# Own-semaphore waits on the Vector and Scalar lines, and per-half placement of the layer-1 token-shift buffers, in a two-layer raw-semaphore kernel

A Trainium2 kernel in raw Bass for eight cores, reviewed for correctness before it was run.

## The reference

~~~python
import numpy as np
import jax
import jax.numpy as jnp
def _softmax(x, axis=-1):
    return jax.nn.softmax(x, axis=axis)
def _gelu(x):
    return jax.nn.gelu(x, approximate=True)
def _silu(x):
    return jax.nn.silu(x)
def _sigmoid(x):
    return jax.nn.sigmoid(x)
def _layernorm(x, axis=-1, eps=1e-5):
    m = jnp.mean(x, axis=axis, keepdims=True)
    v = jnp.var(x, axis=axis, keepdims=True)
    return (x - m) / jnp.sqrt(v + eps)
def _scatter_add(tgt, idx, src, axis=0):
    return tgt.at[idx].add(src)
def _segment_sum(src, seg, n):
    return jax.ops.segment_sum(src, seg, n)
kernel_name = 'mk_recurrent_d2_jaxref_1024_f71ae9'
def setup_inputs(seed: int = 0):
    np.random.seed(seed)
    _w = jnp.asarray
    def _L0_attn_setup():
        import jax, jax.numpy as jnp
        import numpy as np
        def _parallel_scan_affine(log_a, b):
            T = log_a.shape[1]
            la, bv = (log_a, b)
            stride = 1
            while stride < T:
                la_prev = jnp.roll(la, stride, axis=1).at[:, :stride, :].set(0.0)
                bv_prev = jnp.roll(bv, stride, axis=1).at[:, :stride, :].set(0.0)
                bv = jnp.exp(la) * bv_prev + bv
                la = la + la_prev
                stride *= 2
            return bv
        key = jax.random.key(seed)
        kx, kwz, kwh = jax.random.split(key, 3)
        B, T, D = (4, 4096, 1024)
        x = jax.random.normal(kx, (B, T, D), dtype=jnp.float32)
        Wz = jax.random.normal(kwz, (D, D), dtype=jnp.float32) * 0.02
        bz = jnp.zeros((D,), dtype=jnp.float32)
        Wh = jax.random.normal(kwh, (D, D), dtype=jnp.float32) * 0.02
        bh = jnp.zeros((D,), dtype=jnp.float32)
        return {'x': x, 'Wz': Wz, 'bz': bz, 'Wh': Wh, 'bh': bh}
    _L0_attn_in = _L0_attn_setup()
    def _L0_ffn_setup():
        import jax, jax.numpy as jnp
        import numpy as np
        DIM = 1024
        HIDDEN = 3072
        SCALE = 1.0 / 127.0
        def _dequant(w_int, dtype):
            return w_int.astype(dtype) * jnp.asarray(SCALE, dtype)
        key = jax.random.key(seed)
        k_x, k_g, k_u, k_d = jax.random.split(key, 4)
        x = jax.random.normal(k_x, (4, 2048, DIM), dtype=jnp.float32)
        w_gate = jax.random.randint(k_g, (HIDDEN, DIM), -127, 128, dtype=jnp.int32)
        w_up = jax.random.randint(k_u, (HIDDEN, DIM), -127, 128, dtype=jnp.int32)
        w_down = jax.random.randint(k_d, (DIM, HIDDEN), -127, 128, dtype=jnp.int32)
        return {'x': x, 'w_gate': w_gate, 'w_up': w_up, 'w_down': w_down}
    _L0_ffn_in = _L0_ffn_setup()
    def _L1_attn_setup():
        import jax, jax.numpy as jnp
        import numpy as np
        DIM = 1024
        key = jax.random.key(seed)
        kx, kw = jax.random.split(key)
        x = jax.random.normal(kx, (4, 2048, DIM), dtype=jnp.float32)
        W_qkv = jax.random.normal(kw, (3 * DIM, DIM), dtype=jnp.float32) * DIM ** (-0.5)
        return {'x': x, 'W_qkv': W_qkv}
    _L1_attn_in = _L1_attn_setup()
    def _L1_ffn_setup():
        import jax, jax.numpy as jnp
        import numpy as np
        DIM = 1024
        def _reference_tuple_inner(x, W_r, W_k, W_v, mu_r, mu_k):
            B, T, C = x.shape
            x_prev = jnp.concatenate([jnp.zeros((B, 1, C), x.dtype), x[:, :-1, :]], axis=1)
            xr = mu_r * x + (1.0 - mu_r) * x_prev
            xk = mu_k * x + (1.0 - mu_k) * x_prev
            r = jax.nn.sigmoid(jnp.einsum('btc,dc->btd', xr, W_r))
            k = jnp.einsum('btc,dc->btd', xk, W_k)
            k_act = jnp.square(jax.nn.relu(k))
            out = r * jnp.einsum('btc,dc->btd', k_act, W_v)
            new_state = x[:, -1, :]
            return (out, new_state)
        key = jax.random.key(seed)
        ks = jax.random.split(key, 6)
        B, T, C = (8, 2048, DIM)
        x = jax.random.normal(ks[0], (B, T, C), dtype=jnp.float32)
        s = 1.0 / np.sqrt(C)
        W_r = jax.random.uniform(ks[1], (C, C), jnp.float32, -s, s)
        W_k = jax.random.uniform(ks[2], (C, C), jnp.float32, -s, s)
        W_v = jax.random.uniform(ks[3], (C, C), jnp.float32, -s, s)
        mu_r = jax.random.uniform(ks[4], (C,), jnp.float32)
        mu_k = jax.random.uniform(ks[5], (C,), jnp.float32)
        return {'x': x, 'W_r': W_r, 'W_k': W_k, 'W_v': W_v, 'mu_r': mu_r, 'mu_k': mu_k}
    _L1_ffn_in = _L1_ffn_setup()
    _d = {
        "L0_attn_x": _L0_attn_in["x"],
        "L0_attn_Wz": _L0_attn_in["Wz"],
        "L0_attn_bz": _L0_attn_in["bz"],
        "L0_attn_Wh": _L0_attn_in["Wh"],
        "L0_attn_bh": _L0_attn_in["bh"],
        "L0_ffn_w_gate": _L0_ffn_in["w_gate"],
        "L0_ffn_w_up": _L0_ffn_in["w_up"],
        "L0_ffn_w_down": _L0_ffn_in["w_down"],
        "L1_attn_W_qkv": _L1_attn_in["W_qkv"],
        "L1_ffn_W_r": _L1_ffn_in["W_r"],
        "L1_ffn_W_k": _L1_ffn_in["W_k"],
        "L1_ffn_W_v": _L1_ffn_in["W_v"],
        "L1_ffn_mu_r": _L1_ffn_in["mu_r"],
        "L1_ffn_mu_k": _L1_ffn_in["mu_k"],
    }
    _x0 = _d["L0_attn_x"]
    _d["L0_attn_x"] = jax.random.normal(jax.random.fold_in(jax.random.key(seed), 1), (8, 2048, 1024), dtype=_x0.dtype)
    del _x0
    return _d
def reference(L0_attn_x, L0_attn_Wz, L0_attn_bz, L0_attn_Wh, L0_attn_bh, L0_ffn_w_gate, L0_ffn_w_up, L0_ffn_w_down, L1_attn_W_qkv, L1_ffn_W_r, L1_ffn_W_k, L1_ffn_W_v, L1_ffn_mu_r, L1_ffn_mu_k):
    def _L0_attn_ref(x, Wz, bz, Wh, bh):
        import jax, jax.numpy as jnp
        import numpy as np
        def _parallel_scan_affine(log_a, b):
            T = log_a.shape[1]
            la, bv = (log_a, b)
            stride = 1
            while stride < T:
                la_prev = jnp.roll(la, stride, axis=1).at[:, :stride, :].set(0.0)
                bv_prev = jnp.roll(bv, stride, axis=1).at[:, :stride, :].set(0.0)
                bv = jnp.exp(la) * bv_prev + bv
                la = la + la_prev
                stride *= 2
            return bv
        z = jax.nn.sigmoid(jnp.einsum('btd,ed->bte', x, Wz) + bz)
        h_tilde = jnp.einsum('btd,ed->bte', x, Wh) + bh
        log_a = jnp.log(1.0 - z + 1e-08)
        b = z * h_tilde
        h_out = _parallel_scan_affine(log_a, b)
        return h_out
    def _L0_ffn_ref(x, w_gate, w_up, w_down):
        import jax, jax.numpy as jnp
        import numpy as np
        DIM = 1024
        HIDDEN = 3072
        SCALE = 1.0 / 127.0
        def _dequant(w_int, dtype):
            return w_int.astype(dtype) * jnp.asarray(SCALE, dtype)
        wg = _dequant(w_gate, x.dtype)
        wu = _dequant(w_up, x.dtype)
        wd = _dequant(w_down, x.dtype)
        gate = jnp.einsum('bsd,hd->bsh', x, wg)
        up = jnp.einsum('bsd,hd->bsh', x, wu)
        h = jax.nn.silu(gate) * up
        return jnp.einsum('bsh,dh->bsd', h, wd)
    def _L1_attn_ref(x, W_qkv):
        import jax, jax.numpy as jnp
        import numpy as np
        DIM = 1024
        qkv = jnp.einsum('bnd,ed->bne', x, W_qkv)
        B, N, _ = qkv.shape
        qkv = qkv.reshape(B, N, 3, DIM).transpose(2, 0, 1, 3)
        q, k, v = (qkv[0], qkv[1], qkv[2])
        scale = DIM ** (-0.5)
        attn = jnp.einsum('bnd,bmd->bnm', q * scale, k)
        attn = jax.nn.softmax(attn, axis=-1)
        out = jnp.einsum('bnm,bmd->bnd', attn, v)
        return out
    def _L1_ffn_ref(x, W_r, W_k, W_v, mu_r, mu_k):
        import jax, jax.numpy as jnp
        import numpy as np
        DIM = 1024
        def _reference_tuple_inner(x, W_r, W_k, W_v, mu_r, mu_k):
            B, T, C = x.shape
            x_prev = jnp.concatenate([jnp.zeros((B, 1, C), x.dtype), x[:, :-1, :]], axis=1)
            xr = mu_r * x + (1.0 - mu_r) * x_prev
            xk = mu_k * x + (1.0 - mu_k) * x_prev
            r = jax.nn.sigmoid(jnp.einsum('btc,dc->btd', xr, W_r))
            k = jnp.einsum('btc,dc->btd', xk, W_k)
            k_act = jnp.square(jax.nn.relu(k))
            out = r * jnp.einsum('btc,dc->btd', k_act, W_v)
            new_state = x[:, -1, :]
            return (out, new_state)
        return _reference_tuple_inner(x, W_r, W_k, W_v, mu_r, mu_k)[0]
    x = L0_attn_x
    xn = _layernorm(x, axis=-1)
    s = _L0_attn_ref(xn, L0_attn_Wz, L0_attn_bz, L0_attn_Wh, L0_attn_bh)
    g = _silu(_L0_ffn_ref(xn, L0_ffn_w_gate, L0_ffn_w_up, L0_ffn_w_down))
    x = x + s * g
    xn = _layernorm(x, axis=-1)
    s = _L1_attn_ref(xn, L1_attn_W_qkv)
    g = _silu(_L1_ffn_ref(xn, L1_ffn_W_r, L1_ffn_W_k, L1_ffn_W_v, L1_ffn_mu_r, L1_ffn_mu_k))
    x = x + s * g
    return x
~~~

## The kernel before

This version failed with a data race:

~~~text
RaceCondition: Single-core race (core 0)
WRITE(S) without proper synchronization with prior op READ(S) which is DVE instruction #121, but this WRITE is only synchronized with DVE instructions through #120.
Prior Instruction I-1811 : DVE TensorCopy out=[dt.float32@CB_set+48:[[64, 128], [1, 1]]] in=[dt.float32@S_set+38911:[[51712, 128], [1, 1]]]  update:S[s_dve]++1
Current Instruction I-1812 : DVE TensorTensor out=[dt.float32@S_set+37888:[[51712, 128], [1, 1024]]] in=[dt.float32@S_set+37888:[[51712, 128], [1, 1024]], dt.bfloat16@S_set+98304:[[103424, 128], [1, 1024]]] op=AluOpType.mult  update:S[s_dve]++1
  Fil
~~~

~~~python
import collections
import contextlib
import numpy as np
import ml_dtypes
import concourse.bass as bass
import concourse.mybir as mybir
from concourse.bass_utils import run_bass_kernel_spmd
F32 = mybir.dt.float32
BF16 = mybir.dt.bfloat16
I32 = mybir.dt.int32
AF = mybir.ActivationFunctionType
ALU = mybir.AluOpType
AX = mybir.AxisListType
D, T, H = 1024, 2048, 3072
HT = 1024
SP = 512
NC8, NM, NT = 8, 24, 16
QSCALE = float(D) ** -0.5
FSCALE = 1.0 / (127.0 * 127.0)
EPS_LN = 1e-5
EPS_A = 1e-8
XN = 0
HB = XN + 16384
X1 = HB + 24576
XRK = X1 + 16384
TMP = XRK + 16384
WR = TMP + 8192
ZZ = WR + 8192
ST = ZZ + 10240
MD = ST + 2048
COLS = MD + 1024
KACT, WQ, WK = HB, HB + 8192, HB + 16384
PT0, PB = HB, HB + 16384
XR, XK = XRK, XRK + 8192
WD = ZZ
HS = ZZ + 6144
GG = HS + 2048
AQK = ZZ
class Sem:
    def __init__(self, h, name):
        self.h, self.name, self.n = h, name, 0
class Line:
    def __init__(self, eng, sem=None):
        self.eng, self.sem, self.seen = eng, sem, {}
    def after(self, *toks):
        for t in toks:
            if t is not None and t[1] > self.seen.get(t[0].name, 0):
                self.eng.wait_ge(t[0].h, t[1])
                self.seen[t[0].name] = t[1]
    def did(self, ins):
        ins.then_inc(self.sem.h, 1)
        self.sem.n += 1
        return (self.sem, self.sem.n)
def build_program():
    nc = bass.Bass("TRN2", target_bir_lowering=False)
    te, ve, se = nc.tensor, nc.vector, nc.scalar
    def din(name, shape, dt):
        return nc.dram_tensor(name, shape, dt, kind="ExternalInput").ap()
    xt = din("xt", [D, T], F32)
    xk = din("xtok", [T, D], F32)
    wz = din("wz", [NC8, 128, D], F32)
    wh = din("wh", [NC8, 128, D], F32)
    cb = din("cb", [128, 32], F32)
    wg = din("wg", [NM, 128, D], I32)
    wu = din("wu", [NM, 128, D], I32)
    wd = din("wd", [NC8, 128, H], I32)
    wqn = din("wqn", [NC8, 128, D], F32)
    wkn = din("wkn", [NC8, 128, D], F32)
    wvt = din("wvt", [NC8, 128, D], F32)
    wr = din("wr", [NC8, 128, D], F32)
    wk = din("wk", [NC8, 128, D], F32)
    wv = din("wv", [NC8, 128, D], F32)
    onesd = din("onesd", [128, 128], BF16)
    identd = din("identd", [128, 128], BF16)
    out = nc.dram_tensor("out", [D, T], F32, kind="ExternalOutput").ap()
    x1s = nc.dram_tensor("x1s", [NC8, 128, T], F32, kind="Internal").ap()
    gs = nc.dram_tensor("gs", [NC8, 128, T], BF16, kind="Internal").ap()
    es = contextlib.ExitStack()
    S = es.enter_context(nc.sbuf_tensor("S", [128, COLS], BF16))
    ones = es.enter_context(nc.sbuf_tensor("ones", [128, 128], BF16))
    ident = es.enter_context(nc.sbuf_tensor("ident", [128, 128], BF16))
    CB = es.enter_context(nc.sbuf_tensor("CB", [128, 64], F32))
    BN = es.enter_context(nc.sbuf_tensor("BN", [128, 16 * 12], F32))
    MV = es.enter_context(nc.sbuf_tensor("MV", [128, 64], F32))
    DG = es.enter_context(nc.sbuf_tensor("DG", [128, 256], BF16))
    PS = es.enter_context(nc.psum_tensor("PS", [128, 4096], F32))
    def bf(col, n):
        return S[:, col:col + n]
    def fp(col, n):
        return S[:, col:col + 2 * n].bitcast(F32)
    def sem(name):
        return Sem(es.enter_context(nc.semaphore(name)), name)
    def sems(name, n):
        return [sem(f"{name}{i}") for i in range(n)]
    PE, DVE, ACT = Line(te, sem("s_pe")), Line(ve, sem("s_dve")), Line(se, sem("s_act"))
    POOL, SYN = Line(nc.gpsimd), Line(nc.sync)
    def dma(line, dst, src, s):
        line.eng.dma_start(dst, src).then_inc(s.h, 16)
        s.n += 16
        return (s, s.n)
    bank_free = [None] * 8
    ring = collections.deque(range(8))
    def bank():
        b = ring[0]
        ring.rotate(-1)
        PE.after(bank_free[b])
        return b
    def ps(b, n=512):
        return PS[:, b * 512:b * 512 + n]
    def psb(b):
        return PS[:, b * 512:(b + 1) * 512].bitcast(BF16)
    def mms(dst, pairs):
        n = len(pairs)
        for i, (l, r) in enumerate(pairs):
            ins = te.matmul(dst, l, r, start=(i == 0), stop=(i == n - 1))
        return PE.did(ins)
    def mul(o, a, b):
        return DVE.did(ve.tensor_mul(o, a, b))
    def chunks(ap, c):
        return ap.rearrange("p (c j) -> p c j", c=c)
    wseq = []
    w_sem = sems("s_w", 8)
    w_free = [None] * 8
    w_tok = []
    def w_load():
        k = len(w_tok)
        if k < len(wseq):
            POOL.after(w_free[k % 8])
            w_tok.append(dma(POOL, bf(WR + (k % 8) * 1024, 1024), wseq[k], w_sem[k % 8]))
    def w_done(k, tok):
        w_free[k % 8] = tok
        w_load()
    def w_tile(k, c):
        return S[:, WR + (k % 8) * 1024 + c * 128:WR + (k % 8) * 1024 + (c + 1) * 128]
    for h in range(2):
        for m in range(NM):
            wseq += [wg[m], wu[m]]
        for e in range(NC8):
            wseq += [wz[e], wh[e]]
    for h in range(2):
        wseq += [wk[o] for o in range(NC8)]
        for o in range(NC8):
            wseq += [wv[o], wr[o]]
    wpos = 0
    d_sem = sems("s_d", 2)
    d_free = [None, None]
    d_tok = []
    def d_load():
        k = len(d_tok)
        if k < 16:
            POOL.after(d_free[k % 2])
            d_tok.append(dma(POOL, bf(WD + (k % 2) * 3072, 3072), wd[k % 8], d_sem[k % 2]))
    with es:
        c_sem = sem("s_c")
        for dst, src in ((CB[:, 0:32], cb), (ones[:], onesd), (ident[:], identd)):
            c_tok = dma(SYN, dst, src, c_sem)
        NBZ, BH, MUR, MUK, EPS = 32, 8, 16, 24, 40
        xk_sem = sems("s_xk", 8)
        def x_tile(i):
            return fp(X1 + (i % 8) * 2048, 1024)
        xk_tok = [dma(SYN, x_tile(i), xk[i * 128:(i + 1) * 128, :], xk_sem[i]) for i in range(8)]
        for _ in range(8):
            w_load()
        d_load()
        d_load()
        eps_tok = DVE.did(ve.memset(CB[:, EPS:EPS + 1], EPS_LN))
        DVE.after(c_tok)
        nbz_tok = DVE.did(ve.tensor_scalar(CB[:, NBZ:NBZ + 8], CB[:, 0:8], -1.0, None, ALU.mult))
        ACT.after(eps_tok, nbz_tok)
        PE.after(c_tok)
        ln0_tok = {}
        xn_tok = {}
        xnb_free = [None] * 4
        xfree = {}
        def ln0_stats(i):
            DVE.after(xk_tok[i])
            x = x_tile(i)
            b = BN[:, i * 12:i * 12 + 12]
            DVE.did(ve.bn_stats(b[:, 0:6], x[:, 0:512]))
            t = DVE.did(ve.bn_stats(b[:, 6:12], x[:, 512:1024]))
            DVE.after(t)
            ln0_tok[i] = DVE.did(ve.bn_aggr(MV[:, i * 2:i * 2 + 2], b))
        def ln0_rstd(i, n=1):
            var = MV[:, i * 2:(i + n) * 2].rearrange("p (t k) -> p t k", k=2)[:, :, 1:2]
            rs = MV[:, 32 + i:32 + i + n].rearrange("p (t k) -> p t k", k=1)
            ACT.after(ln0_tok[i + n - 1])
            t = ACT.did(se.activation(rs, var, AF.Ln, bias=CB[:, EPS:EPS + 1]))
            ACT.after(t)
            t = ACT.did(se.activation(rs, rs, AF.Exp, scale=-0.5))
            for q in range(i, i + n):
                ln0_tok[q] = t
        def ln0_norm(i):
            xb = bf(XRK + (i % 4) * 1024, 1024)
            DVE.after(ln0_tok[i], xnb_free[i % 4])
            t = DVE.did(ve.tensor_scalar(xb, x_tile(i), MV[:, i * 2:i * 2 + 1], MV[:, 32 + i:33 + i],
                                         ALU.subtract, ALU.mult))
            ln0_tok[i] = t
            xfree[i] = t
            if i + 8 < NT:
                SYN.after(t)
                xk_tok.append(dma(SYN, x_tile(i + 8), xk[(i + 8) * 128:(i + 9) * 128, :], xk_sem[i]))
        def ln0_transpose(i):
            xb = bf(XRK + (i % 4) * 1024, 1024)
            PE.after(ln0_tok[i])
            b = bank()
            for c in range(NC8):
                ins = te.transpose(psb(b)[:, c * 128:(c + 1) * 128], xb[:, c * 128:(c + 1) * 128], ident[:])
            t = PE.did(ins)
            xnb_free[i % 4] = t
            h, off = i // 8, (i % 8) * 128
            dst = chunks(bf(XN + h * 8192, 8192), 8)[:, :, off:off + 128]
            ACT.after(t)
            t = ACT.did(se.activation(dst, chunks(psb(b), 8), AF.Identity))
            bank_free[b] = t
            xn_tok[i] = t
        for i in range(8):
            ln0_stats(i)
            ln0_rstd(i)
            ln0_norm(i)
            if i < 4:
                ln0_transpose(i)
        late0 = collections.deque()
        for i in range(8, NT, 4):
            late0.append(lambda i=i: [ln0_stats(q) for q in range(i, i + 4)])
            late0.append(lambda i=i: (ln0_rstd(i, 4), [ln0_norm(q) for q in range(i, i + 4)]))
            late0.append(lambda: None)
            late0.append(lambda i=i: [ln0_transpose(q) for q in range(i, i + 2)])
            late0.append(lambda i=i: [ln0_transpose(q) for q in range(i + 2, i + 4)])
        hs_free = collections.deque([None] * 4)
        hs_slot = collections.deque(range(4))
        h_tok = {}
        def xn_span(h, c, s):
            return S[:, XN + h * 8192 + c * 1024 + s * 512:XN + h * 8192 + c * 1024 + (s + 1) * 512]
        def gate_up(h, m, s, k):
            PE.after(w_tok[k])
            bg = bank()
            mm = mms(ps(bg), [(w_tile(k, c), xn_span(h, c, s)) for c in range(NC8)])
            q = hs_slot[0]
            hs_slot.rotate(-1)
            sil = bf(HS + q * 512, 512)
            ACT.after(mm, hs_free.popleft())
            at = ACT.did(se.activation(sil, ps(bg), AF.Silu, scale=1.0 / 127.0))
            bank_free[bg] = at
            PE.after(w_tok[k + 1])
            bu = bank()
            mm = mms(ps(bu), [(w_tile(k + 1, c), xn_span(h, c, s)) for c in range(NC8)])
            DVE.after(mm, at)
            vt = mul(bf(HB + m * 1024 + s * 512, 512), sil, ps(bu))
            bank_free[bu] = vt
            hs_free.append(vt)
            h_tok[m, s] = vt
            return mm
        x1_sem = sems("s_x1", 8)
        xs_sem = sems("s_xs", 8)
        x_tok, xs_tok, x1_tok = {}, {}, {}
        g_free = [None, None]
        mix_free = [None, None]
        scan_tok = {}
        CAR = 48
        def x_load(h, e):
            x_tok[h, e] = dma(SYN, fp(X1 + e * 2048, 1024), xt[e * 128:(e + 1) * 128, h * HT:(h + 1) * HT], x1_sem[e])
        def down_mix(h, e, kd, k):
            gslot = GG + (e % 2) * 1024
            PE.after(d_tok[kd])
            gt = None
            for s in range(2):
                b = bank()
                if e == 0:
                    PE.after(h_tok[NM - 1, s])
                mm = mms(ps(b), [(S[:, WD + (kd % 2) * 3072 + m * 128:WD + (kd % 2) * 3072 + (m + 1) * 128],
                                  bf(HB + m * 1024 + s * 512, 512)) for m in range(NM)])
                ACT.after(mm, g_free[e % 2])
                gt = ACT.did(se.activation(bf(gslot + s * 512, 512), ps(b), AF.Silu, scale=FSCALE))
                bank_free[b] = gt
            d_free[kd % 2] = mm
            d_load()
            av = fp(TMP + (e % 2) * 4096, 1024)
            zv = fp(TMP + (e % 2) * 4096 + 2048, 1024)
            PE.after(w_tok[k], w_tok[k + 1])
            for s in range(2):
                c0 = slice(s * 512, (s + 1) * 512)
                b = bank()
                mm = mms(ps(b), [(w_tile(k, c), xn_span(h, c, s)) for c in range(NC8)])
                ACT.after(mm, mix_free[e % 2])
                at = ACT.did(se.activation(av[:, c0], ps(b), AF.Sigmoid, scale=-1.0, bias=CB[:, NBZ + e:NBZ + e + 1]))
                bank_free[b] = at
                b = bank()
                mm = mms(ps(b), [(w_tile(k + 1, c), xn_span(h, c, s)) for c in range(NC8)])
                DVE.after(at)
                zt = DVE.did(ve.tensor_scalar(zv[:, c0], av[:, c0], 1.0, -1.0, ALU.subtract, ALU.mult))
                DVE.after(zt, mm)
                bt = DVE.did(ve.scalar_tensor_tensor(zv[:, c0], ps(b), CB[:, BH + e:BH + e + 1], zv[:, c0],
                                                     ALU.add, ALU.mult))
                bank_free[b] = bt
            w_done(k, mm)
            w_done(k + 1, mm)
            t = DVE.did(ve.tensor_scalar(av, av, EPS_A, None, ALU.add))
            DVE.after(t, bt, scan_tok.get(e))
            init = 0.0 if h == 0 else CB[:, CAR + e:CAR + e + 1]
            t = DVE.did(ve.tensor_tensor_scan(zv, av, zv, init, ALU.mult, ALU.add))
            DVE.after(t)
            if h == 0:
                scan_tok[e] = DVE.did(ve.tensor_copy(CB[:, CAR + e:CAR + e + 1], zv[:, 1023:1024]))
            DVE.after(gt)
            t = mul(zv, zv, bf(gslot, 1024))
            g_free[e % 2] = t
            DVE.after(t, x_tok[h, e])
            x1v = fp(X1 + e * 2048, 1024)
            t = DVE.did(ve.tensor_add(x1v, zv, x1v))
            mix_free[e % 2] = t
            x1_tok[h, e] = t
            SYN.after(t)
            xs_tok[h, e] = dma(SYN, x1s[e, :, h * HT:(h + 1) * HT], x1v, xs_sem[e])
            return mm
        mub, rstd = fp(ST, 512), fp(ST + 1024, 512)
        xn1_tok = {}
        xrk_tok = {}
        xrk_free = None
        def ln1_steps(h, xn_ready):
            steps = []
            st = {}
            for s in range(2):
                xv = chunks(fp(X1, 8192), 8)[:, :, s * 512:(s + 1) * 512]
                xb = bf(TMP, 4096)
                sq = bf(TMP + 4096, 4096)
                def cast(xv=xv, xb=xb, sq=sq):
                    DVE.after(x1_tok[h, 7], st.get("tmp"))
                    st["xb"] = DVE.did(ve.tensor_copy(chunks(xb, 8), xv))
                    ACT.after(x1_tok[h, 7], st.get("tmp"))
                    st["sq"] = ACT.did(se.activation(chunks(sq, 8), xv, AF.Square))
                def sums(xb=xb, sq=sq):
                    PE.after(st["xb"])
                    st["bx"] = bank()
                    st["mx"] = mms(ps(st["bx"]), [(ones[:], xb[:, c * 512:(c + 1) * 512]) for c in range(NC8)])
                    PE.after(st["sq"])
                    st["bq"] = bank()
                    st["mq"] = mms(ps(st["bq"]), [(ones[:], sq[:, c * 512:(c + 1) * 512]) for c in range(NC8)])
                def stat():
                    DVE.after(st["mx"], st.get("aff"))
                    t = DVE.did(ve.tensor_scalar(mub, ps(st["bx"]), 1.0 / D, None, ALU.mult))
                    bank_free[st["bx"]] = t
                    DVE.after(t)
                    t = mul(rstd, mub, mub)
                    DVE.after(t, st["mq"])
                    t = DVE.did(ve.scalar_tensor_tensor(rstd, ps(st["bq"]), 1.0 / D, rstd, ALU.mult, ALU.subtract))
                    bank_free[st["bq"]] = t
                    ACT.after(t)
                    t = ACT.did(se.activation(rstd, rstd, AF.Ln, bias=CB[:, EPS:EPS + 1]))
                    ACT.after(t)
                    st["rstd"] = ACT.did(se.activation(rstd, rstd, AF.Exp, scale=-0.5))
                def affine(q, s=s):
                    xq = chunks(fp(X1 + q * 8192, 4096), 4)[:, :, s * 512:(s + 1) * 512]
                    tq = chunks(fp(TMP + q * 4096, 2048), 4)
                    mb = bass.broadcast_tensor_aps(xq, mub.rearrange("p (c j) -> p c j", c=1))[1]
                    rb = bass.broadcast_tensor_aps(xq, rstd.rearrange("p (c j) -> p c j", c=1))[1]
                    dst = chunks(bf(XN + h * 8192 + q * 4096, 4096), 4)[:, :, s * 512:(s + 1) * 512]
                    DVE.after(st["mq"])
                    t = DVE.did(ve.tensor_sub(tq, xq, mb))
                    DVE.after(t, st["rstd"], xn_ready)
                    t = mul(dst, tq, rb)
                    st["tmp"] = st["aff"] = t
                    xn1_tok[h, s] = t
                steps += [cast, lambda: None, sums, stat, lambda: affine(0), lambda: affine(1)]
                steps[-2] = lambda affine=affine: affine(0)
                steps[-1] = lambda affine=affine: affine(1)
            def edge():
                xf = chunks(bf(XN + h * 8192, 8192), 8)[:, :, 0:1]
                DVE.after(xn1_tok[h, 0], xrk_free)
                dst = [chunks(bf(o, 8192), 8)[:, :, 0:1] for o in (XR, XK)]
                mus = [CB[:, o:o + 8].rearrange("p (c j) -> p c j", c=8) for o in (MUR, MUK)]
                if h == 0:
                    for o, mu in zip(dst, mus):
                        mul(o, xf, mu)
                else:
                    pv = chunks(bf(XN, 8192), 8)[:, :, 1023:1024]
                    df = chunks(bf(MD + 1016, 8), 8)
                    t = DVE.did(ve.tensor_sub(df, xf, pv))
                    DVE.after(t)
                    for o, mu in zip(dst, mus):
                        t = mul(o, df, mu)
                        DVE.after(t)
                        DVE.did(ve.tensor_add(o, o, pv))
            def mix(c, part):
                lo, hi = (1, 512) if part == 0 else (512, 1024)
                base = XN + h * 8192 + c * 1024
                x, p = S[:, base + lo:base + hi], S[:, base + lo - 1:base + hi - 1]
                df = S[:, MD:MD + hi - lo]
                DVE.after(xn1_tok[h, part], st.get("md"), xrk_free)
                t = DVE.did(ve.tensor_sub(df, x, p))
                DVE.after(t)
                DVE.did(ve.scalar_tensor_tensor(S[:, XR + c * 1024 + lo:XR + c * 1024 + hi], df,
                                                CB[:, MUR + c:MUR + c + 1], p, ALU.mult, ALU.add))
                t = DVE.did(ve.scalar_tensor_tensor(S[:, XK + c * 1024 + lo:XK + c * 1024 + hi], df,
                                                    CB[:, MUK + c:MUK + c + 1], p, ALU.mult, ALU.add))
                st["md"] = t
                xrk_tok[h, part] = t
            steps.append(edge)
            for part in range(2):
                for c in range(0, NC8, 2):
                    steps.append(lambda c=c, part=part: (mix(c, part), mix(c + 1, part)))
            return collections.deque(steps)
        def step(queue, n=1):
            for _ in range(n):
                if queue:
                    queue.popleft()()
        pe_tok = None
        late1 = None
        for h in range(2):
            order = [(m, s) for m in range(NM) for s in range(2)]
            if h == 0:
                order = [(m, 0) for m in range(3)] + [(m, 1) for m in range(3)] + order[6:]
            for n, (m, s) in enumerate(order):
                k = wpos + 2 * m
                if h == 0 and n == 1:
                    for i in range(4, 8):
                        ln0_transpose(i)
                if m == 0:
                    for i in range(8 * h + 4 * s, 8 * h + 4 * s + 4):
                        PE.after(xn_tok[i])
                mm = gate_up(h, m, s, k)
                if s == 1:
                    w_done(k, mm)
                    w_done(k + 1, mm)
                    if h == 0 and m >= 3:
                        step(late0)
                    elif h == 1:
                        step(late1)
                if h == 0 and not late0 and not x_tok:
                    SYN.after(*xfree.values())
                    for e in range(NC8):
                        x_load(0, e)
                if h == 1 and s == 1 and not late1 and (1, 0) not in x_tok:
                    for e in range(NC8):
                        SYN.after(xs_tok[0, e], xn1_tok[0, 1])
                        x_load(1, e)
            step(late1 if h else late0, 99)
            wpos += 2 * NM
            for e in range(NC8):
                pe_tok = down_mix(h, e, h * 8 + e, wpos + 2 * e)
            wpos += 2 * NC8
            late1 = ln1_steps(h, pe_tok)
            l0_tok = pe_tok
        f_sem = sem("s_fold")
        wvt_sem = sem("s_wvt")
        kt_slot = collections.deque(range(2))
        RS, TS, SG, GO = GG, HS, GG + 1024, ZZ
        r_free = [None] * 2
        t_free = [None] * 2
        go_sem = sems("s_go", 4)
        go_tok = [None] * 4
        g_tok = {}
        kact_tok = {}
        rk_free = [None, None]
        sg_free = None
        ng = 0
        wvt_tok = None
        POOL.after(l0_tok)
        for c in range(NC8):
            dma(POOL, bf(WQ + c * 1024, 1024), wqn[c], f_sem)
            fold_tok = dma(POOL, bf(WK + c * 1024, 1024), wkn[c], f_sem)
        for h in range(2):
            for o in range(NC8):
                k = wpos + o
                PE.after(w_tok[k])
                for s in range(2):
                    PE.after(xrk_tok[h, s])
                    b = bank()
                    mm = mms(ps(b), [(w_tile(k, c), S[:, XK + c * 1024 + s * 512:XK + c * 1024 + (s + 1) * 512])
                                     for c in range(NC8)])
                    rt = bf(HS + s * 512, 512)
                    ACT.after(mm, rk_free[s], l0_tok)
                    at = ACT.did(se.activation(rt, ps(b), AF.Relu))
                    bank_free[b] = at
                    DVE.after(at)
                    rk_free[s] = kact_tok[s] = mul(bf(KACT + o * 1024 + s * 512, 512), rt, rt)
                w_done(k, mm)
                if h == 0:
                    step(late1)
            xk_free = mm
            wpos += NC8
            for o in range(NC8):
                k = wpos + 2 * o
                PE.after(w_tok[k], w_tok[k + 1])
                bk, vm = [], []
                for s in range(2):
                    PE.after(kact_tok[s])
                    b = bank()
                    vm.append(mms(ps(b), [(w_tile(k, c), S[:, KACT + c * 1024 + s * 512:KACT + c * 1024 + (s + 1) * 512])
                                          for c in range(NC8)]))
                    bk.append(b)
                rtok = []
                for s in range(2):
                    b = bank()
                    mm = mms(ps(b), [(w_tile(k + 1, c), S[:, XR + c * 1024 + s * 512:XR + c * 1024 + (s + 1) * 512])
                                     for c in range(NC8)])
                    ACT.after(mm, r_free[s], *rk_free)
                    rtok.append(ACT.did(se.activation(bf(RS + s * 512, 512), ps(b), AF.Sigmoid)))
                    bank_free[b] = rtok[s]
                w_done(k, mm)
                w_done(k + 1, mm)
                tt = []
                for s in range(2):
                    tv = fp(HS + s * 1024, 512)
                    DVE.after(rtok[s], vm[s], t_free[s])
                    t = mul(tv, bf(RS + s * 512, 512), ps(bk[s]))
                    r_free[s] = bank_free[bk[s]] = t
                    tt.append(t)
                for s in range(2):
                    tv = fp(HS + s * 1024, 512)
                    sg = bf(SG + s * 512, 512)
                    ACT.after(tt[s], t_free[s])
                    at = ACT.did(se.activation(sg, tv, AF.Sigmoid))
                    gq = ng % 4
                    gv = bf(GO + gq * 512, 512)
                    DVE.after(at, go_tok[gq])
                    t_free[s] = mul(gv, tv, sg)
                    SYN.after(t_free[s])
                    go_tok[gq] = dma(SYN, gs[o, :, h * HT + s * SP:h * HT + (s + 1) * SP], gv, go_sem[gq])
                    g_tok[o, h, s] = go_tok[gq]
                    ng += 1
                if h == 0:
                    step(late1, 2)
                    if not late1 and wvt_tok is None:
                        POOL.after(xn1_tok[1, 1])
                        for c in range(NC8):
                            wvt_tok = dma(POOL, bf(TMP + c * 1024, 1024), wvt[c], wvt_sem)
                    if o == 0:
                        xrk_free = None
            wpos += 2 * NC8
            rk_pe = mm
        PE.after(fold_tok)
        aq_tok = None
        for c in range(NC8):
            for hf in range(2):
                b = bank()
                mm = mms(ps(b), [(S[:, WQ + e * 1024 + c * 128:WQ + e * 1024 + (c + 1) * 128],
                                  S[:, WK + e * 1024 + hf * 512:WK + e * 1024 + (hf + 1) * 512]) for e in range(NC8)])
                ACT.after(mm, *t_free, *go_tok)
                aq_tok = ACT.did(se.activation(bf(AQK + c * 1024 + hf * 512, 512), ps(b), AF.Identity))
                bank_free[b] = aq_tok
        fold_pe = mm
        VV, YY = X1, XRK
        v_tok = {}
        y_tok = {}
        def xn_tile(tt, c):
            col = XN + (tt // 8) * 8192 + c * 1024 + (tt % 8) * 128
            return S[:, col:col + 128]
        def v_unit(tt, hf):
            PE.after(wvt_tok)
            b = bank()
            mm = mms(ps(b), [(xn_tile(tt, c), S[:, TMP + c * 1024 + hf * 512:TMP + c * 1024 + (hf + 1) * 512])
                             for c in range(NC8)])
            DVE.after(mm, *[xs_tok[1, e] for e in range(NC8)])
            v_tok[tt, hf] = DVE.did(ve.tensor_copy(bf(VV + tt * 1024 + hf * 512, 512), ps(b)))
            bank_free[b] = v_tok[tt, hf]
        def y_unit(e, q):
            PE.after(aq_tok)
            b = bank()
            mm = mms(ps(b), [(S[:, AQK + c * 1024 + e * 128:AQK + c * 1024 + (e + 1) * 128], xn_span(q // 2, c, q % 2))
                             for c in range(NC8)])
            DVE.after(mm)
            y_tok[e, q] = DVE.did(ve.tensor_copy(bf(YY + e * 2048 + q * 512, 512), ps(b)))
            bank_free[b] = y_tok[e, q]
        vq = collections.deque((tt, hf) for tt in range(NT) for hf in range(2))
        for _ in range(8):
            v_unit(*vq.popleft())
        for e in range(NC8):
            y_unit(e, 0)
        ring = collections.deque([6, 7])
        s_free = list(bank_free[0:4])
        p_free = [bank_free[4], bank_free[5]]
        pb_free = [None] * 4
        pt_tok = {}
        pt_free = [None, None]
        XC, GC, RB = WR, WR + 4096, WR + 6144
        OUTC = [ZZ + 8192, ZZ + 9216, ST, ST + 1024]
        xc_sem, gc_sem, o_sem = sems("s_xc", 4), sems("s_gc", 4), sems("s_o", 4)
        xc_tok, gc_tok, o_tok = {}, {}, {}
        fin_free = [None] * 4
        rb_tok = {}
        rbuf_free = [None, None]
        dg_free = [None]
        def fin_load(n):
            q, dc = n // 8, n % 8
            SYN.after(fin_free[n % 4], rk_pe, xs_tok[0, dc], xs_tok[1, dc], g_tok[dc, q // 2, q % 2])
            xc_tok[n] = dma(SYN, fp(XC + (n % 4) * 1024, 512), x1s[dc, :, q * 512:(q + 1) * 512], xc_sem[n % 4])
            gc_tok[n] = dma(SYN, bf(GC + (n % 4) * 512, 512), gs[dc, :, q * 512:(q + 1) * 512], gc_sem[n % 4])
        for n in range(4):
            fin_load(n)
        def mx(j, i):
            return CB[:, 56 + (j % 2) * 4 + i:57 + (j % 2) * 4 + i]
        exp_tok = {}
        def scores(j):
            for e in range(NC8):
                PE.after(y_tok[e, j // 4])
            PE.after(*s_free)
            t = []
            for sp in range(4):
                mm = mms(ps(sp), [(S[:, YY + c * 2048 + j * 128:YY + c * 2048 + (j + 1) * 128],
                                   xn_span(sp // 2, c, sp % 2)) for c in range(NC8)])
                if sp % 2:
                    DVE.after(mm, exp_tok.get(j - 2))
                    t.append(DVE.did(ve.reduce_max(mx(j, sp // 2), PS[:, (sp - 1) * 512:(sp + 1) * 512], axis=AX.X)))
            DVE.after(*t)
            t = DVE.did(ve.tensor_scalar(mx(j, 2), mx(j, 0), mx(j, 1), -QSCALE, ALU.max, ALU.mult))
            ACT.after(t, pb_free[j % 4], fold_pe)
            exp_tok[j] = ACT.did(se.activation(bf(PB + (j % 4) * 2048, 2048), PS[:, 0:2048], AF.Exp, scale=QSCALE,
                                               bias=mx(j, 2), accum_out=mx(j, 3)))
            s_free[:] = [exp_tok[j]]
        def p_transpose(j):
            q, i = j // 4, j % 4
            pb = bf(PB + (j % 4) * 2048, 2048)
            dst = chunks(bf(PT0 + (q % 2) * 8192, 8192), 16)
            PE.after(exp_tok[j])
            for g in range(2):
                PE.after(p_free[g])
                for tt in range(8):
                    ins = te.transpose(psb(4 + g)[:, tt * 128:(tt + 1) * 128],
                                       pb[:, (g * 8 + tt) * 128:(g * 8 + tt + 1) * 128], ident[:])
                t = PE.did(ins)
                DVE.after(t, pt_free[q % 2], fold_pe)
                p_free[g] = DVE.did(ve.tensor_copy(dst[:, g * 8:(g + 1) * 8, i * 128:(i + 1) * 128], chunks(psb(4 + g), 8)))
                pt_tok[j, g] = p_free[g]
            pb_free[j % 4] = t
        RC = 40
        def recip(j):
            q, i = j // 4, j % 4
            DVE.after(exp_tok[j])
            rc = CB[:, 42 + (j % 4):43 + (j % 4)]
            t = DVE.did(ve.reciprocal(rc, mx(j, 3)))
            DVE.after(t, dg_free[0])
            t = DVE.did(ve.tensor_scalar(DG[:, 0:128], ident[:], rc, None, ALU.mult))
            DVE.after(t)
            t = DVE.did(ve.scalar_tensor_tensor(DG[:, 128:256], ident[:], rc, DG[:, 0:128], ALU.mult, ALU.subtract))
            b = bank()
            PE.after(t)
            te.matmul(PS[:, b * 512:b * 512 + 128], ones[:], DG[:, 0:128], start=True, stop=False)
            mm = PE.did(te.matmul(PS[:, b * 512:b * 512 + 128], ones[:], DG[:, 128:256], start=False, stop=True))
            dg_free[0] = mm
            DVE.after(mm, rbuf_free[q % 2])
            rb_tok[q] = DVE.did(ve.tensor_copy(fp(RB + (q % 2) * 1024 + i * 256, 128), PS[:, b * 512:b * 512 + 128]))
            bank_free[b] = rb_tok[q]
        def av_unit(q, dc):
            for tt in range(NT):
                PE.after(v_tok[tt, dc // 4])
            for j in range(4 * q, 4 * q + 4):
                PE.after(pt_tok[j, 0], pt_tok[j, 1])
            b = bank()
            mm = mms(ps(b), [(S[:, VV + tt * 1024 + dc * 128:VV + tt * 1024 + (dc + 1) * 128],
                              bf(PT0 + (q % 2) * 8192 + tt * 512, 512)) for tt in range(NT)])
            pt_free[q % 2] = mm
            n = q * 8 + dc
            ov = fp(OUTC[n % 4], 512)
            DVE.after(mm, rb_tok[q], o_tok.get(n - 4))
            t = mul(ov, ps(b), fp(RB + (q % 2) * 1024, 512))
            bank_free[b] = t
            rbuf_free[q % 2] = t
            DVE.after(t, gc_tok[n])
            t = mul(ov, ov, bf(GC + (n % 4) * 512, 512))
            DVE.after(t, xc_tok[n])
            t = DVE.did(ve.tensor_add(ov, ov, fp(XC + (n % 4) * 1024, 512)))
            fin_free[n % 4] = t
            SYN.after(t)
            o_tok[n] = dma(SYN, out[dc * 128:(dc + 1) * 128, q * 512:(q + 1) * 512], ov, o_sem[n % 4])
            if n + 4 < 32:
                fin_load(n + 4)
        for j in range(NT):
            q, i = j // 4, j % 4
            scores(j)
            if q == 0:
                for _ in range(6):
                    v_unit(*vq.popleft())
            else:
                av_unit(q - 1, 2 * i)
                av_unit(q - 1, 2 * i + 1)
            if q < 3:
                y_unit(2 * i, q + 1)
                y_unit(2 * i + 1, q + 1)
            p_transpose(j)
            recip(j)
        for dc in range(NC8):
            av_unit(3, dc)
        SYN.after(*[o_tok[n] for n in range(28, 32)])
    return nc
def pack_w(W, nM, nK):
    W = np.asarray(W)
    W4 = W.reshape(nM, 128, nK, 128)
    return np.ascontiguousarray(W4.transpose(0, 3, 2, 1)).reshape(nM, 128, nK * 128)
def cols(v):
    return np.asarray(v, np.float32).reshape(NC8, 128).T
def make_weight_inputs(L0_attn_Wz, L0_attn_bz, L0_attn_Wh, L0_attn_bh,
                       L0_ffn_w_gate, L0_ffn_w_up, L0_ffn_w_down, L1_attn_W_qkv,
                       L1_ffn_W_r, L1_ffn_W_k, L1_ffn_W_v, L1_ffn_mu_r,
                       L1_ffn_mu_k):
    d = {}
    d["wz"] = pack_w(np.asarray(L0_attn_Wz, np.float32), NC8, NC8)
    d["wh"] = pack_w(np.asarray(L0_attn_Wh, np.float32), NC8, NC8)
    d["cb"] = np.ascontiguousarray(np.concatenate(
        [cols(L0_attn_bz), cols(L0_attn_bh), cols(L1_ffn_mu_r), cols(L1_ffn_mu_k)], axis=1))
    d["wg"] = pack_w(np.asarray(L0_ffn_w_gate, np.int32), NM, NC8)
    d["wu"] = pack_w(np.asarray(L0_ffn_w_up, np.int32), NM, NC8)
    d["wd"] = pack_w(np.asarray(L0_ffn_w_down, np.int32), NC8, NM)
    qkv = np.asarray(L1_attn_W_qkv, np.float32)
    d["wqn"] = np.ascontiguousarray(qkv[0:D].reshape(NC8, 128, D))
    d["wkn"] = np.ascontiguousarray(qkv[D:2 * D].reshape(NC8, 128, D))
    d["wvt"] = np.ascontiguousarray(qkv[2 * D:3 * D].T.reshape(NC8, 128, D))
    d["wr"] = pack_w(np.asarray(L1_ffn_W_r, np.float32), NC8, NC8)
    d["wk"] = pack_w(np.asarray(L1_ffn_W_k, np.float32), NC8, NC8)
    d["wv"] = pack_w(np.asarray(L1_ffn_W_v, np.float32), NC8, NC8)
    d["onesd"] = np.ones((128, 128), dtype=ml_dtypes.bfloat16)
    d["identd"] = np.eye(128, dtype=ml_dtypes.bfloat16)
    return d
def kernel(L0_attn_x, L0_attn_Wz, L0_attn_bz, L0_attn_Wh, L0_attn_bh,
           L0_ffn_w_gate, L0_ffn_w_up, L0_ffn_w_down, L1_attn_W_qkv,
           L1_ffn_W_r, L1_ffn_W_k, L1_ffn_W_v, L1_ffn_mu_r, L1_ffn_mu_k):
    x = np.asarray(L0_attn_x, np.float32)
    B = x.shape[0]
    assert B == 8
    base = make_weight_inputs(L0_attn_Wz, L0_attn_bz, L0_attn_Wh, L0_attn_bh,
                              L0_ffn_w_gate, L0_ffn_w_up, L0_ffn_w_down,
                              L1_attn_W_qkv, L1_ffn_W_r, L1_ffn_W_k, L1_ffn_W_v,
                              L1_ffn_mu_r, L1_ffn_mu_k)
    in_maps = []
    for c in range(B):
        m = dict(base)
        m["xt"] = np.ascontiguousarray(x[c].T)
        m["xtok"] = np.ascontiguousarray(x[c])
        in_maps.append(m)
    nc = build_program()
    res = run_bass_kernel_spmd(nc, in_maps, core_ids=list(range(8)))
    outs = [np.ascontiguousarray(np.asarray(r["out"]).T) for r in res.results]
    return np.stack(outs, axis=0).astype(np.float32)
~~~

## The change

The change makes every `after` call on the Vector and Scalar lines also wait for that engine's own latest increment, so same-engine dependences no longer rely on queue order. The token-mixed operands `XR` and `XK` now have one home per sequence half. Half 0 stays in `XRK`; half 1 takes over `X1` once the residual has been stored to DRAM, so half 1 can be prepared while half 0 is still being multiplied. The placeholder `xrk_free` goes, and the ReLU staging tile now waits on `t_free`.

~~~diff
--- before.py
+++ after.py
@@ -30,20 +30,22 @@
 MD = ST + 2048
 COLS = MD + 1024
 KACT, WQ, WK = HB, HB + 8192, HB + 16384
 PT0, PB = HB, HB + 16384
-XR, XK = XRK, XRK + 8192
+XRH, XKH = (XRK, X1), (XRK + 8192, X1 + 8192)
 WD = ZZ
 HS = ZZ + 6144
 GG = HS + 2048
 AQK = ZZ
 class Sem:
     def __init__(self, h, name):
         self.h, self.name, self.n = h, name, 0
 class Line:
-    def __init__(self, eng, sem=None):
-        self.eng, self.sem, self.seen = eng, sem, {}
+    def __init__(self, eng, sem=None, own=False):
+        self.eng, self.sem, self.own, self.seen = eng, sem, own, {}
     def after(self, *toks):
+        if self.own:
+            toks += ((self.sem, self.sem.n),)
         for t in toks:
             if t is not None and t[1] > self.seen.get(t[0].name, 0):
                 self.eng.wait_ge(t[0].h, t[1])
                 self.seen[t[0].name] = t[1]
@@ -91,9 +93,9 @@
     def sem(name):
         return Sem(es.enter_context(nc.semaphore(name)), name)
     def sems(name, n):
         return [sem(f"{name}{i}") for i in range(n)]
-    PE, DVE, ACT = Line(te, sem("s_pe")), Line(ve, sem("s_dve")), Line(se, sem("s_act"))
+    PE, DVE, ACT = Line(te, sem("s_pe")), Line(ve, sem("s_dve"), True), Line(se, sem("s_act"), True)
     POOL, SYN = Line(nc.gpsimd), Line(nc.sync)
     def dma(line, dst, src, s):
         line.eng.dma_start(dst, src).then_inc(s.h, 16)
         s.n += 16
@@ -314,10 +316,10 @@
             return mm
         mub, rstd = fp(ST, 512), fp(ST + 1024, 512)
         xn1_tok = {}
         xrk_tok = {}
-        xrk_free = None
         def ln1_steps(h, xn_ready):
+            XR, XK = XRH[h], XKH[h]
             steps = []
             st = {}
             for s in range(2):
                 xv = chunks(fp(X1, 8192), 8)[:, :, s * 512:(s + 1) * 512]
@@ -364,9 +366,11 @@
                 steps[-2] = lambda affine=affine: affine(0)
                 steps[-1] = lambda affine=affine: affine(1)
             def edge():
                 xf = chunks(bf(XN + h * 8192, 8192), 8)[:, :, 0:1]
-                DVE.after(xn1_tok[h, 0], xrk_free)
+                DVE.after(xn1_tok[h, 0], xn1_tok[h, 1])
+                if h == 1:
+                    DVE.after(*[xs_tok[1, e] for e in range(NC8)])
                 dst = [chunks(bf(o, 8192), 8)[:, :, 0:1] for o in (XR, XK)]
                 mus = [CB[:, o:o + 8].rearrange("p (c j) -> p c j", c=8) for o in (MUR, MUK)]
                 if h == 0:
                     for o, mu in zip(dst, mus):
@@ -384,9 +388,9 @@
                 lo, hi = (1, 512) if part == 0 else (512, 1024)
                 base = XN + h * 8192 + c * 1024
                 x, p = S[:, base + lo:base + hi], S[:, base + lo - 1:base + hi - 1]
                 df = S[:, MD:MD + hi - lo]
-                DVE.after(xn1_tok[h, part], st.get("md"), xrk_free)
+                DVE.after(xn1_tok[h, part], st.get("md"))
                 t = DVE.did(ve.tensor_sub(df, x, p))
                 DVE.after(t)
                 DVE.did(ve.scalar_tensor_tensor(S[:, XR + c * 1024 + lo:XR + c * 1024 + hi], df,
                                                 CB[:, MUR + c:MUR + c + 1], p, ALU.mult, ALU.add))
@@ -458,8 +462,9 @@
         for c in range(NC8):
             dma(POOL, bf(WQ + c * 1024, 1024), wqn[c], f_sem)
             fold_tok = dma(POOL, bf(WK + c * 1024, 1024), wkn[c], f_sem)
         for h in range(2):
+            XR, XK = XRH[h], XKH[h]
             for o in range(NC8):
                 k = wpos + o
                 PE.after(w_tok[k])
                 for s in range(2):
@@ -467,17 +472,16 @@
                     b = bank()
                     mm = mms(ps(b), [(w_tile(k, c), S[:, XK + c * 1024 + s * 512:XK + c * 1024 + (s + 1) * 512])
                                      for c in range(NC8)])
                     rt = bf(HS + s * 512, 512)
-                    ACT.after(mm, rk_free[s], l0_tok)
+                    ACT.after(mm, rk_free[s], *t_free)
                     at = ACT.did(se.activation(rt, ps(b), AF.Relu))
                     bank_free[b] = at
                     DVE.after(at)
                     rk_free[s] = kact_tok[s] = mul(bf(KACT + o * 1024 + s * 512, 512), rt, rt)
                 w_done(k, mm)
                 if h == 0:
                     step(late1)
-            xk_free = mm
             wpos += NC8
             for o in range(NC8):
                 k = wpos + 2 * o
                 PE.after(w_tok[k], w_tok[k + 1])
@@ -523,10 +527,8 @@
                     if not late1 and wvt_tok is None:
                         POOL.after(xn1_tok[1, 1])
                         for c in range(NC8):
                             wvt_tok = dma(POOL, bf(TMP + c * 1024, 1024), wvt[c], wvt_sem)
-                    if o == 0:
-                        xrk_free = None
             wpos += 2 * NC8
             rk_pe = mm
         PE.after(fold_tok)
         aq_tok = None
@@ -621,9 +623,8 @@
                 DVE.after(t, pt_free[q % 2], fold_pe)
                 p_free[g] = DVE.did(ve.tensor_copy(dst[:, g * 8:(g + 1) * 8, i * 128:(i + 1) * 128], chunks(psb(4 + g), 8)))
                 pt_tok[j, g] = p_free[g]
             pb_free[j % 4] = t
-        RC = 40
         def recip(j):
             q, i = j // 4, j % 4
             DVE.after(exp_tok[j])
             rc = CB[:, 42 + (j % 4):43 + (j % 4)]
~~~

## The check

The check is the build for the chip, then a run in the instruction-level simulator with its race detector on. The run must end, and the outputs must be finite and agree with the reference within bounds. The ways it can end:

A. it passes
B. a data race: two accesses to the same memory (SBUF, PSUM or DRAM) that nothing orders, a PSUM bank conflict among them
C. a semaphore race: a wait that different increments can meet, or an increment or clear that is not ordered with a wait and can change what the wait sees
D. deadlock or hang: instructions wait on each other for ever, whether the build finds the cycle, the simulator stops, or the run times out
E. NaN or inf turns up in an output or on the way
F. wrong values: finite, but they differ from the reference by more than the check allows
G. a read of memory that was never written or still holds another tile's data, or an access out of bounds
H. the build refuses the kernel: no space, an operand or instruction that the hardware rules do not allow, or a check of the builder such as low-precision accumulation
I. the chip stops the program with an error

## The review, before the run

**Same-engine order (the reported failure).** The carry copy reads `zv[:, 1023:1024]`, and the gate multiply then overwrites `zv`. `DVE.after(gt)` sits between them and now adds `(self.sem, self.sem.n)`, so the copy has finished. This agrees with the Trainium skill's VectorE page, which says the pipeline drain is no data fence.

The rule only helps where an `after` precedes the instruction, so the exceptions matter:
- The second `bn_stats` writes other BN columns.
- `tensor_scalar(av, av, EPS_A…)` follows `bt` directly. The last reader of `av` is `zt`, already waited on by `DVE.after(zt, mm)`; `bt` does not touch `av`.
- In `edge` and `mix`, the consecutive XR and XK writes are disjoint, and `df` is only read. The next `mix` waits before rewriting it.
- Every ACT instruction has an `ACT.after` before it.

PE has no own wait, but it writes only PSUM. Each bank returns through an evacuation that waited on PE.

**X1 reused as half-1 XR/XK.** Earlier accessors include:
- the residual adds and LN reads on DVE, covered by own order;
- the ACT `Square`, covered because `affine` waits `st["mq"]` and PE waited `st["sq"]`;
- the eight stores, covered by `DVE.after(*[xs_tok[1, e] …])`.

`edge` runs after both `affine` passes. Later, VV overwrites X1 after `DVE.after(mm, …)`, and that PE token follows every half-1 XR/XK read. YY overwrites XRK by the same argument. `XR, XK` are rebound inside `ln1_steps`, so the queued closures keep the right half.

**Step counts.** `ln1_steps` yields 12 + 1 + 8 = 21 steps. Layer-0 half 1 pops 24. Layer-1 half 0 pops 8, then 2 per `o`, and empties at `o == 6`. Hence `xrk_tok[1, s]` and `wvt_tok` exist before use, and TMP is free by `xn1_tok[1, 1]`.

**ZZ overlays.**
- `rt` lies inside the s = 0 `tv` tile; `*t_free` orders ACT behind the last DVE read from half 0. Dropping `l0_tok` is harmless because `mm` is a later PE token.
- GO lies on WD slot 0, whose PE reads are older.
- AQK covers GO and HS, and waits `*t_free, *go_tok`.
- OUTC starts at ZZ+8192, beyond AQK.

**HB overlays.** WQ and WK wait `l0_tok`. PB and PT wait `fold_pe`. KACT is rewritten only after a later PE token.

**TMP in down_mix, half 1.** `mix_free` predates ln1's use of TMP. The ACT write also waits `mm`, though, and PE had waited `h_tok[23, s]`, a DVE tick after the last `affine`.

**PSUM.** `sums` holds two banks; at most four are allocated before `stat` frees them, from a ring of eight. In attention, banks 0–3, 4–5 and 6–7 are separate. `reduce_max` reads banks 0–1 while PE fills 2–3, and exp follows both maxima.

**Semaphores.** There are 176 weight loads over eight slots, and each slot's next load follows its consumer. `f_sem` and `wvt_sem` are waited at their totals, 256 and 128. The `go`, `xc`, `gc` and `o` slots never have two DMAs in flight. Every wait names an instruction emitted earlier, including the own waits, so no cycle is possible.

**Initialisation and indices.** XR/XK column 0 comes from `edge` and columns 1–1023 from `mix`. V units number 8 + 24 = 32. CB columns 40, 42–45, 48–55 and 56–63 are disjoint.

**Numerics.** Integer weights are exact in bf16, and `FSCALE` accounts for both 1/127 factors. The shift is `p + mu*(x-p)`. Scores use Wq^T Wk and the row maximum. The reciprocal is carried as two bf16 parts. Layer 0 contributes values in the thousands, so the O(1) layer-1 term adds little relative error.

**Least trusted.** The layer-1 phase deserves the least trust, because the earlier run stopped in the first `down_mix` and exercised none of its overlays. No unordered pair remains there after the checks above.

Chances: A 0.80, B 0.06, C 0.01, D 0.01, E 0.02, F 0.05, G 0.02, H 0.02, I 0.01.

Forecast: A.

## The result

The version passed the check.

## Why

**The reported pair.** The earlier run stopped on the pair of DVE instructions I-1811, a copy out of `S_set+38911`, and I-1812, which writes 1024 float32 columns from `S_set+37888`. In float32 columns, `(TMP + 2048) / 2` is 37888 and column 1023 of `zv` is 38911. CB column 48 is `CAR + 0`. So this is the carry copy of `down_mix(0, 0, …)` and the gate multiply after it.

The scan token was waited for, but the copy's token was only stored in `scan_tok[e]`. Being on one queue did not satisfy the detector. `DVE.after(gt)` stands between the two, and `toks += ((self.sem, self.sem.n),)` now makes it wait for the copy as well. The new version passing is direct evidence that this pair is closed.

**Where no `after` stands.** The own wait is emitted only inside `after`, so adjacent instructions without one stay unordered. `ve.tensor_scalar(av, av, EPS_A, None, ALU.add)` has none before it. It holds because `DVE.after(zt, mm)` has already waited for the last DVE reader of `av`, and the `bt` instruction does not touch `av`. Moving an `av` read into that instruction would have left a race (not run).

**XR and XK of half 1.** `ln1_steps` yields 21 steps: 12 for normalisation, one `edge` and eight mixes. In layer 1 half 0, the first loop takes 8, and the second takes two per `o`. Step 13, `edge`, therefore runs at the end of `o == 2`. The half-0 `wr` products of `o` 3 to 7 still have to read `XR`.

In the earlier text `xrk_free` was never anything but None, and both halves shared `XRK`. By reading, half 1 would have replaced data that half 0 still needed, whichever already emitted token it waited for; that run stopped before reaching it. `XRH, XKH = (XRK, X1), (XRK + 8192, X1 + 8192)` separates the two.

**X1 as the new home.** The residual must have left X1 first:
- `DVE.after(*[xs_tok[1, e] for e in range(NC8)])` orders the eight stores.
- `DVE.after(xn1_tok[h, 0], xn1_tok[h, 1])` orders the normalisation reads on DVE.
- The ACT `Square` is ordered through `PE.after(st["sq"])`, then `st["mq"]`, which `affine` waits for.

If nothing ordered them behind the stores, the mixes could overwrite rows that a store was still reading (not run).

**The ReLU tile.** `rt` for s = 0 covers HS to HS+512, inside `tv` for s = 0, HS to HS+1024. DVE emits both `tt` multiplies, then `t_free[0]`, then `t_free[1]`. At the end of half 0, ACT had waited for DVE only through `tt[1]` of `o == 7`. The bank that PE takes next was last used at `o == 6`, and the mixes behind `xrk_tok[1, s]` were emitted by `o == 6`, so `mm` does not cover the read either. `ACT.after(mm, rk_free[s], *t_free)` does. With the older `l0_tok`, ACT could have written under the DVE read (not run).

**No hang from own waits.** Each own wait names `self.sem.n`, the count of increments already emitted on that engine, so none waits for a later instruction.

**Not settled.** The parts of the change were never run separately, so only the carry race is shown to have needed repair. The pass does not report how close the values lie to the bound, nor what the extra waits cost.

## On a chip

The pass leaves open real timing and the cost of the added waits, which nothing shown measures for this kernel. It also leaves open the numeric margin: the Trainium skill's ScalarE page gives a measured error of up to 165 ULP for exp, and the run shown reports only that the bounds were met.

## The review in hindsight

The forecast was right. The deciding step was to look for the places that the own wait does not reach: "The rule only helps where an `after` precedes the instruction, so the exceptions matter". It then closed each exception, by disjoint columns, by the last reader or by a later wait. The ordering of the X1 overlay and the count of 21 steps, with the queue emptying at `o == 6`, were also worked out rather than assumed.

Two points are looser than they look. The review says that its argument for the fix "agrees with" the VectorE page. The page's measurement concerns a same-engine read after a write, while the reported pair is a write after a read. The detector's message is the evidence for that pair.

"Layer 0 contributes values in the thousands" is stated without working. A short estimate supports it: dequantised weights are near uniform on ±1, so 1024 normalised terms give a gate of standard deviation about 18. The 3072-term down product of the gated values then reaches thousands, and the scan output that multiplies it averages candidates of standard deviation about 0.64 (1024 terms, weights of scale 0.02).

The review also counted the steps without adding that `edge` falls at `o == 2`. That number shows why half 1 needed its own home.

## What to carry to other kernels

In raw-semaphore code, being on the Vector engine's queue did not, for the race detector, order a write after an earlier read of the same bytes. Either wait for the reader's token or have the wait helper add the engine's own latest count. When a helper adds it, list the instructions with no helper call before them and close each by its last reader or writer. When prepared work is interleaved with work that still uses a buffer, count the steps to find the trip at which the first overwrite is emitted, and check that a placeholder token is ever assigned.
